# A change to a kernel

A Trainium2 kernel in raw Bass. Each change is traced through the code before it is run; then its result is given, and at the end why.

## The inputs

From the reference program:

~~~python
kernel_name = 'mk_prb_d1_jaxref_r4_2dd148'
~~~

The reference program's inputs, by name, type and shape:

~~~text
L0_attn_x: float32 [4, 1024, 256]
L0_attn_Wq: float32 [256, 256]
L0_attn_bq: float32 [256]
L0_attn_Wk: float32 [256, 256]
L0_attn_bk: float32 [256]
L0_attn_Wv: float32 [256, 256]
L0_attn_bv: float32 [256]
L0_attn_Wo: float32 [256, 256]
L0_attn_bo: float32 [256]
L0_ffn_router_w: float32 [16, 256]
L0_ffn_router_b: float32 [16]
L0_ffn_w1: float32 [1024, 256]
L0_ffn_b1: float32 [1024]
L0_ffn_w2: float32 [256, 1024]
L0_ffn_b2: float32 [256]
~~~

## The kernel

This version passes the check below. Parts that the changes do not touch are left out, as marked.

~~~python
from contextlib import ExitStack
import numpy as np
import concourse.bass as bass
from concourse import mybir
F32 = mybir.dt.float32
BF16 = mybir.dt.bfloat16
I32 = mybir.dt.int32
ALU = mybir.AluOpType
ACT = mybir.ActivationFunctionType
AX = mybir.AxisListType
P = 128
B, T, D = 4, 1024, 256
H, HD = 16, 16
F, NBLK, TOPK = 1024, 16, 4
NT = T // P
KB = D // P
FB = F // P
GH = 4
NG = H // GH
GROUPS = B * NG
HALF = 512
QTR = 256
VW = HD + 1
OW = 32
NTERM = 6
NPIECE = 3
KROWS = NTERM * HD
SROWS = KROWS + NPIECE
Q_PIECE = (0, 1, 2, 0, 1, 0)
K_PIECE = (0, 0, 0, 1, 1, 2)
BIG = 1e30
LOWEST = -3e38
EPS = 1e-5
SCALE = 1.0 / float(HD) ** 0.5
RSQRT_MAGIC = float(0x5F3759DF)
NEWTON = 3
LN_CHAIN = 3 + 3 * NEWTON
LN_STEPS = 2 * NT + LN_CHAIN
WARM = 18
UNITS = [(0, j) for j in (0, 1, 2, 3)] + [(1, j) for j in (0, 7, 1, 6, 2, 5, 3, 4)]
NU = len(UNITS)
MAXU = [(3, 0, 512), (2, 0, 384), (1, 0, 256), (0, 0, 128), (4, 0, 512), (5, 0, 512), (6, 0, 512), (7, 0, 512),
        (7, 1, 512), (6, 1, 384), (5, 1, 256), (4, 1, 128)]
HALF_OF = [i // 4 for i, c, w in MAXU]
BANKS, P_COLS, STACKS = 7, 2304, 3
MOST = 4
RUNS = ((0, 1, 2, 3), (4, 5, 6, 7), (8, 9, 10, 11))
AHEAD = NU * GH + 8
SPARE = 4000
STACK_INC = 16 * 2
Y_INC = 16 * 2
PIECES_INC = 16 * 2 * NTERM
def chain(b, r):
    return b * 4 + r - 1
def diagonal(c, j):
    return j * P >= c * HALF
def hid(b, q, *blocks):
    return [("hid", b, q, m) for m in blocks]
def ffn(b, *tiles):
    return [("ffn", b, t, part) for t in tiles for part in range(2)]
def proj(b, *halves):
    return [("proj", b, r, c) for r, c in halves]
def xnT_of(b, *pairs):
    return [("xnT", b, u) for u in pairs]
def values_of(b, *tiles):
    return [("v", b, t) for t in tiles]
def out_of(b, *pairs):
    return [("out", b, u) for u in pairs]
COST = {"hid": 2 * 4 * QTR + QTR, "ffn": FB // 2 * 4 * D, "proj": KB * 4 * HALF, "v": KB * 4 * (D + NBLK),
        "xnT": 4 * 2 * P, "unselT": NT * P, "out": 4 * 4 * D, "outl": 3 * 4 * D, "maxT": P, "bo": KB * 4 * D}
ON_S = ("xnT", "proj", "v", "hid")
FIRST = (xnT_of(0, 0, 1) + proj(0, (0, 0), (1, 0)) + xnT_of(0, 2, 3) + proj(0, (0, 1), (1, 1))
         + values_of(0, *range(NT)) + proj(0, (2, 0), (2, 1), (3, 0), (3, 1)) + [("bo",), ("unselT", 0)]
         + hid(0, 0, *range(FB)))
def after(k, works):
    return [(k, what) for what in works]
# ... lines 77 to 123 left out
def width(k):
    c, j = UNITS[k]
    return (c + 1) * HALF - max(c * HALF, j * P)
def regions():
    owner, at, over = [-4 * NU] * (P_COLS // P), [], []
    for u in range(-3 * NU, GROUPS * NU):
        w = width(u % NU) // P
        first = min(range(len(owner) - w + 1), key=lambda i: (max(owner[i:i + w]), sum(owner[i:i + w])))
        if u >= 0:
            at.append(first * P)
            over.append(max(owner[first:first + w]))
        owner[first:first + w] = [u] * w
    return at, over
PROBS_AT, PROBS_OVER = regions()
READ = {"ffn": 810, "maxT": 500, "unselT": 1500, "out": 1450, "outl": 800, "bo": 900,
        "hid": 830, "xnT": 1140, "proj": 1380, "v": 830}
CHORE = {"norm": 4900, "turn": 2900, "route": 3000, "found": 6000, "stats": 800, "variance": 1800, "guess": 1000,
         "newton": 1450}
LATE, FREED = 460, 370
SPLIT, PLACE = 1200, 16000
POOL = {"split": 3600, "sin": 5640, "cos": 5640, "add": 5640, "high": 2500, "rest": 5100, "mid": 2500,
        "low": 5100, "xn": 1580, "bias": 5700}
CHAIN = ("sin", "cos", "add", "high", "rest", "mid", "low")
RELOAD = 60000
NORMALISED = {0: 1, 3: 2, 7: 3}
def arrange():
    order, bank, before = [], {}, {}
# ... lines 151 to 158 left out
    def pool_work(ready, *works):
        pool_todo.extend((ready, what) for what in works)
    def pump():
        nonlocal pool_free
        while pool_todo and pool_free <= clock:
            able = [todo for todo in pool_todo if todo[0] <= clock]
            if not able:
                return
            todo = min(able, key=lambda todo: todo[1][0] != "split")
            pool_todo.remove(todo)
            pool.append(todo[1])
            pool_free = max(pool_free, todo[0]) + POOL[todo[1][0]]
            if todo[1][0] == "split":
                split[todo[1][1:]] = pool_free + SPLIT
    def engine_of(kind):
        return "scalar" if kind in ON_S or kind == "score" else "vector"
    def may_fill(kind):
        engine = engine_of(kind)
        held = sum(reader[i] == engine and free[i] > clock for i in range(BANKS))
        return min(free) <= clock and held < MOST
    def fill(what, columns):
        nonlocal clock
        at = min(range(BANKS), key=lambda i: free[i])
        clock = max(clock, free[at]) + columns
        if user[at] is not None:
            before[what] = user[at]
        bank[what], user[at], reader[at] = at, what, engine_of(what[0])
        return at
    def read(what, at, columns):
        engine = engine_of(what[0])
        ready[engine] = max(ready[engine], clock + LATE) + columns
        free[at] = ready[engine] + FREED
    def do_max():
        nonlocal maxed, wide
        what = maxima[maxed]
        i, c, w = MAXU[what[2] // GH]
        order.append(what)
        wide = w > P
        maxed += 1
        read(what, fill(what, w), 5 * w // 2 + (160 if i > 3 and c == 0 else 310))
        n, k = (maxed - 1) // (NU * GH), (maxed - 1) % (NU * GH) + 1
        if k in (4 * GH, NU * GH):
            pool_work(ready["vector"], ("split", n, 0 if k == 4 * GH else 1))
    def do_score(n, k, h):
        nonlocal scored, wide
        what = ("score", n, k, h)
        order.append(what)
        wide = not diagonal(*UNITS[k])
        scored += 1
        read(what, fill(what, width(k) + (P if diagonal(*UNITS[k]) else 0)), 11 * width(k) // 5 + 30)
        exps[scored] = free[bank[what]]
    def run_end():
        at = summed % NU
        return summed + sum(len(run) for run in RUNS if at in run)
    def do_norm():
        chore = next(chore for chore in chores if chore[2][0] == "norm")
        chores.remove(chore)
        chores.insert(0, (0, 0, chore[2]))
        do_chore()
# ... lines 218 to 252 left out
    def chore_ready():
        able = [chore for chore in chores if chore[0] <= clock]
        return able and (ready["vector"] <= clock or any(due <= scored for _, due, _ in able))
# ... lines 256 to 274 left out
    def turn_ready():
        return bool(to_turn) and split.get(to_turn[0], clock + 1) <= clock
    def do_turn():
        work = to_turn.pop(0)
        do_work([("maxT",) + work])
        placed[work] = ready["vector"] + PLACE
    def max_ready():
        return maxed < len(maxima) and maxed < scored + AHEAD and may_fill("max")
    def wide_max_ready():
        return max_ready() and MAXU[maxima[maxed][2] // GH][2] > P
    def score_ready(n, k):
        if k in (0, 4) and placed.get((n, k // 4), clock + 1) > clock:
            return False
        return may_fill("score")
    first = list(FIRST)
# ... lines 290 to 350 left out
    pool.extend(what for _, what in pool_todo)
    return order, bank, before, pool
LAST = ["run", "norm"] + [("outl", t) for t in range(NT // 2, NT)]
ORDER, BANK, BEFORE, POOL_ORDER = arrange()
SPLITS = {what[1:]: i for i, what in enumerate(what for what in POOL_ORDER if what[0] == "split")}
STEPS = ORDER[len(FIRST):]
S_ORDER = [what for what in ORDER if what[0] in ON_S + ("score",)]
M_ORDER = [what[:3] for what in ORDER if what[0] in READ and what[0] not in ON_S and (what[0] != "ffn" or what[3] == 1)
           or what[0] == "max"]
S_COUNT = {what: n + 1 for n, what in enumerate(S_ORDER)}
M_COUNT = {what: n + 1 for n, what in enumerate(M_ORDER)}
def block_kernel(nc, x, wqT, bq, wkT, bk, wvT, bv, woT, bo, rwT, rb, w1T, b1, w2T, b2,
                 cos_c, sin_c, ident_c, identb_c, tri_c, sel_c, term_scratch, max_scratch, y_scratch, out):
    with ExitStack() as ctx:
        def sb(name, shape, dt=F32):
            return ctx.enter_context(nc.sbuf_tensor(name, shape, dt))
        def sem(name):
            return ctx.enter_context(nc.semaphore(name))
        banks = ctx.enter_context(nc.psum_tensor("banks", [P, BANKS, HALF], F32))
        o_bank = ctx.enter_context(nc.psum_tensor("o_bank", [P, HALF], F32))
# ... lines 371 to 386 left out
        ident = sb("ident", [P, P])
# ... lines 388 to 390 left out
        sel = sb("sel", [P, FB, P], BF16)
        pieces = sb("pieces", [P, 2, NPIECE, T], BF16)
        q_st = sb("q_st", [P, STACKS, GH, T], BF16)
        k_st = sb("k_st", [P, STACKS, GH, T], BF16)
# ... lines 395 to 412 left out
        max_neg = sb("max_neg", [P, GH * 4])
        max_rest = sb("max_rest", [P, GH * 4])
        max_pc = sb("max_pc", [P, 2, P], BF16)
        max_pcT = sb("max_pcT", [NPIECE * GH * 4, 2, P], BF16)
        recip = sb("recip", [P, HALF // 32])
        stats = sb("stats", [P, NT, 6])
        mv = sb("mv", [P, NT, 2])
        rstd = sb("rstd", [P, NT])
        var = sb("var", [P, NT])
        guess = sb("guess", [P, NT], I32)
        square = sb("square", [P, NT])
        warm = sb("warm", [P, 2])
        x_in = sem("x_in")
        x_pair_in = [sem(f"x_pair_in{u}") for u in range(NT // 2 - 1)]
        acc_in = [sem("acc_in0"), sem("acc_in1")]
        ident_in = sem("ident_in")
        bqk_in = sem("bqk_in")
        bias_in = sem("bias_in")
        wqk_in, wv_in, w1_in, w2_in, wo_in = (sem(n) for n in ("wqk_in", "wv_in", "w1_in", "w2_in", "wo_in"))
        mask_in = sem("mask_in")
        rope_in = sem("rope_in")
        ones_set = sem("ones_set")
        pad_set = sem("pad_set")
        ln_step = sem("ln_step")
        xn_ready = sem("xn_ready")
        acc_ready = [sem("acc_ready0"), sem("acc_ready1")]
        s_fill = sem("s_fill")
        s_out = sem("s_out")
        m_fill = sem("m_fill")
        m_out = sem("m_out")
        dve_step = sem("dve_step")
        first_rope, first_high, first_rest, first_mid, first_low = (
            sem(n) for n in ("first_rope", "first_high", "first_rest", "first_mid", "first_low"))
        turned = sem("turned")
        rotated = sem("rotated")
        roped = sem("roped")
        high_done = sem("high_done")
# ... lines 450 to 461 left out
        wo_last_in = sem("wo_last_in")
        bv_spread = sem("bv_spread")
        normed = sem("normed")
        y_out = [sem("y_out0"), sem("y_out1")]
        y_in = [sem("y_in0"), sem("y_in1")]
        stored = [sem("stored0"), sem("stored1")]
        x_rows = x.rearrange("(b t p) d -> b p t d", p=P, t=NT)
        out_rows = out.rearrange("(b t p) d -> b p t d", p=P, t=NT)
        def rope_pair(r):
            return rope_sb[:, r % 2, 0, :], rope_sb[:, r % 2, 1, :]
        block = ctx.enter_context(nc.Block())
        @block.sync
        def _(sp):
            for u in range(NT // 2):
                t = slice(2 * u, 2 * u + 2)
                sp.dma_start(x_sb[:, t, :], x_rows[0][:, t, :]).then_inc((*x_pair_in, x_in)[u], 16)
            sp.dma_start(ident[:], ident_c).then_inc(ident_in, 16)
            sp.dma_start(wq_sb[:], wqT.rearrange("(k p) n -> p k n", p=P)).then_inc(wqk_in, 16)
            sp.dma_start(wk_sb[:], wkT.rearrange("(k p) n -> p k n", p=P)).then_inc(wqk_in, 16)
            sp.dma_start(bqk_sb[:, 0, :], bq).then_inc(bqk_in, 16)
            sp.dma_start(bqk_sb[:, 1, :], bk).then_inc(bqk_in, 16)
            sp.dma_start(cos_sb[:], cos_c).then_inc(rope_in, 16)
            sp.dma_start(sin_sb[:], sin_c).then_inc(rope_in, 16)
            sp.dma_start(wv_sb[:, :, 0:D], wvT.rearrange("(k p) n -> p k n", p=P)).then_inc(wv_in, 16)
            sp.dma_start(wv_sb[:, :, D:D + NBLK], rwT.rearrange("(k p) n -> p k n", p=P)).then_inc(wv_in, 16)
            sp.dma_start(rb_sb[:], rb.partition_broadcast(P)).then_inc(bias_in, 16)
            sp.dma_start(bo_sb[:], bo.partition_broadcast(P)).then_inc(bias_in, 16)
            sp.dma_start(b2_sb, b2.partition_broadcast(P)).then_inc(bias_in, 16)
            sp.dma_start(b1_sb[:], b1).then_inc(bias_in, 16)
# ... lines 491 to 497 left out
            def term_rows(b, r, t):
                return term_scratch[b % 2, r, :, :, t].rearrange("c d n -> (c d) n")
            def load_acc(b, h):
                if b:
                    sp.wait_ge(stored[h], b * 16)
                t = slice(h * NT // 2, (h + 1) * NT // 2)
                sp.dma_start(acc[:, t, :], x_rows[b][:, t, :]).then_inc(acc_in[h], 16)
            def load_x(b):
                sp.wait_ge(s_out, S_COUNT["xnT", b - 1, NT // 2 - 1])
                sp.dma_start(x_sb[:], x_rows[b]).then_inc(x_in, 16)
            def store_out(b, h):
                sp.wait_ge(m_out, M_COUNT["out", b, 2 * h + 1])
                t = slice(h * NT // 2, (h + 1) * NT // 2)
                sp.dma_start(out_rows[b, :, t, :], acc[:, t, :]).then_inc(stored[h], 16)
            def store_first_pieces(r):
                for piece, done in enumerate((first_high, first_mid, first_low)):
                    sp.wait_ge(done, 2 * r + 2)
                    for t in range(NTERM):
                        if (Q_PIECE, K_PIECE)[r][t] == piece:
                            sp.dma_start(term_rows(0, r, t)[0:GH * HD], pieces[0:GH * HD, r, piece, :]).then_inc(
                                first_out[r], 16)
            def store_other_pieces(r):
                for t in range(NTERM):
                    piece = (Q_PIECE, K_PIECE)[r][t]
                    sp.dma_start(term_rows(0, r, t)[GH * HD:P], pieces[GH * HD:P, r, piece, :]).then_inc(
                        pieces_out[0], 16)
            def load_first_stack():
                for qk, stack in enumerate((q_st, k_st)):
                    sp.wait_ge(first_out[qk], NTERM * 16)
                    heads = term_scratch[0, qk, 0:GH]
                    sp.dma_start(stack[0:KROWS, 0], heads.rearrange("c d t n -> (d t) c n")).then_inc(stacked[0], 16)
            def store_pieces(b, r):
                for piece, done in enumerate((high_done, mid_done, low_done)):
                    sp.wait_ge(done, chain(b, r))
                    for t in range(NTERM):
                        if (Q_PIECE, K_PIECE)[r % 2][t] == piece:
                            sp.dma_start(term_rows(b, r, t), pieces[:, r % 2, piece, :]).then_inc(
                                pieces_out[r // 2], 16)
            def load_stacks(n):
                if n >= GROUPS:
                    return
                b, g = n // NG, n % NG
                mb, at = g // 2, n % STACKS
                sp.wait_ge(pieces_out[mb], (b + 1) * PIECES_INC)
                if n >= STACKS:
                    sp.wait_ge(s_out, S_COUNT["score", n - STACKS, NU - 1, GH - 1])
                for qk, stack in enumerate((q_st, k_st)):
                    heads = term_scratch[b % 2, 2 * mb + qk, (g % 2) * GH:(g % 2 + 1) * GH]
                    sp.dma_start(stack[0:KROWS, at], heads.rearrange("c d t n -> (d t) c n")).then_inc(stacked[at], 16)
            def place_maxima(n, half):
                if n >= GROUPS:
                    return
                sp.wait_ge(m_out, M_COUNT["maxT", n, half])
                if n:
                    sp.wait_ge(max_rows[half], n * 16)
                sp.dma_start(max_scratch[half], max_pcT[:, half, :]).then_inc(max_out[half], 16)
                sp.wait_ge(max_out[half], (n + 1) * 16)
                sp.dma_start(q_st[KROWS:SROWS, n % STACKS, :, half * HALF:(half + 1) * HALF],
                             max_scratch[half].rearrange("(k c i) m -> k c (i m)", k=NPIECE, c=GH)).then_inc(
                                 max_rows[half], 16)
            def store_y(n, c):
                b = n // NG
                if b >= 2 and n % NG == 0:
                    sp.wait_ge(y_in[c], (b - 1) * Y_INC)
                sp.wait_ge(normed, 2 * n + c + 1)
                sp.dma_start(y_scratch[b % 2, n % NG, :, c * HALF:(c + 1) * HALF], o_norm[:, c, :]).then_inc(y_out[c], 16)
            def load_y(b, c, first, stop):
                sp.wait_ge(y_out[c], (b * NG + stop) * 16)
                sp.wait_ge(low_done, chain(min(b + 1, B - 1), 2))
                if b:
                    sp.wait_ge(m_fill, M_COUNT["out", b - 1, 3])
                at = first % 2 * GH * HD
                values = y_scratch[b % 2, first:stop, :, c * HALF:(c + 1) * HALF]
                values = values.rearrange("g (h v) q -> (g h) v q", h=GH)[:, 0:HD, :]
                sp.dma_start(yT[at:at + (stop - first) * GH * HD, first // 2, c * HALF:(c + 1) * HALF],
                             values).then_inc(y_in[c], 16)
            load_acc(0, 0)
            load_acc(0, 1)
            sp.wait_ge(pad_set, 2)
            for h in range(GH):
                d = (H - GH + h) * HD
                sp.dma_start(wo_last[h * OW:h * OW + HD, :], woT[d:d + HD, :]).then_inc(wo_last_in, 16)
            load_x(1)
            store_first_pieces(0)
            store_first_pieces(1)
            load_first_stack()
            store_other_pieces(0)
            store_other_pieces(1)
            load_stacks(1)
            place_maxima(0, 0)
            store_pieces(0, 2)
# ... lines 589 to 638 left out
            for u in range(2, 4):
                sp.wait_ge(m_out, M_COUNT["outl", 2 * u + 1])
                t = slice(2 * u, 2 * u + 2)
                sp.dma_start(out_rows[B - 1, :, t, :], acc[:, t, :]).then_inc(stored[1], 16)
            sp.wait_ge(stored[0], B * 16)
            sp.wait_ge(stored[1], (B + 1) * 16)
        @block.gpsimd
        def _(pool):
            def rotate(step, b, r):
                y, y2 = rope_pair(r)
                if step == "sin":
                    pool.wait_ge(turned, chain(b, r))
                    nc.gpsimd.tensor_tensor(y2, y2, sin_sb[:], ALU.mult).then_inc(rotated, 1)
                elif step == "cos":
                    nc.gpsimd.tensor_tensor(y, y, cos_sb[:], ALU.mult).then_inc(rotated, 1)
                else:
                    pool.wait_ge(rotated, chain(b, r) * 2)
                    nc.gpsimd.tensor_tensor(y, y, y2, ALU.add).then_inc(roped, 1)
            def split(step, b, r):
                y, y2 = rope_pair(r)
                high, mid, low = (pieces[:, r % 2, piece, :] for piece in range(NPIECE))
                if step == "high":
                    pool.wait_ge(roped, chain(b, r))
# ... lines 662 to 665 left out
                    else:
                        pool.wait_ge(pieces_out[1], b * PIECES_INC)
                    nc.gpsimd.tensor_copy(high, y).then_inc(high_done, 1)
                elif step == "rest":
                    pool.wait_ge(high_done, chain(b, r))
                    nc.gpsimd.tensor_tensor(y2, y, high, ALU.subtract).then_inc(rest_done, 1)
                elif step == "mid":
                    pool.wait_ge(rest_done, chain(b, r))
                    nc.gpsimd.tensor_copy(mid, y2).then_inc(mid_done, 1)
                else:
                    pool.wait_ge(mid_done, chain(b, r))
                    nc.gpsimd.tensor_tensor(low, y2, mid, ALU.subtract).then_inc(low_done, 1)
            def normalise_x(b, t):
                if t == 0:
                    pool.wait_ge(ln_step, (b + 1) * LN_STEPS + LN_CHAIN)
                nc.gpsimd.tensor_scalar(x_sb[:, t, :], x_sb[:, t, :], mv[:, t, 0:1], rstd[:, t:t + 1],
                                        ALU.subtract, ALU.mult).then_inc(xn_ready, 1)
            def split_maxima(n, half):
                if n == 0 and half == 0:
                    pool.wait_ge(pad_set, 6)
                pool.wait_ge(m_out, M_COUNT["max", n, (NU if half else 4) * GH - 1])
                if n:
                    pool.wait_ge(m_out, M_COUNT["maxT", n - 1, half])
                top = row_max[:, n % 2, half].rearrange("p h i -> p (h i)")
                done = 4 * SPLITS[n, half]
                nc.gpsimd.tensor_scalar(max_neg[:], top, -1.0, None, ALU.mult).then_inc(max_step, 1)
                pool.wait_ge(max_step, done + 1)
                high, mid, low = (max_pc[:, half, k * GH * 4:(k + 1) * GH * 4] for k in range(NPIECE))
                nc.gpsimd.tensor_copy(high, max_neg[:]).then_inc(max_step, 1)
                pool.wait_ge(max_step, done + 2)
                nc.gpsimd.tensor_tensor(max_rest[:], max_neg[:], high, ALU.subtract).then_inc(max_step, 1)
                pool.wait_ge(max_step, done + 3)
                nc.gpsimd.tensor_copy(mid, max_rest[:]).then_inc(max_step, 1)
                pool.wait_ge(max_step, done + 4)
                nc.gpsimd.tensor_tensor(low, max_rest[:], mid, ALU.subtract).then_inc(max_pcs, 1)
            def add_biases(b, h):
                t = slice(h * NT // 2, (h + 1) * NT // 2)
                pool.wait_ge(acc_in[h], b * 16 + 16)
                nc.gpsimd.tensor_tensor(acc[:, t, :], acc[:, t, :], bo_sb[:, None, :].broadcast_to([P, NT // 2, D]),
                                        ALU.add).then_inc(acc_ready[h], 1)
            nc.gpsimd.memset(unselT[:], 0.0).then_inc(ones_set, 1)
            nc.gpsimd.memset(v_sb[:, :, :, :, HD:VW], 1.0).then_inc(ones_set, 1)
            pool.wait_ge(xn_ready, NT)
            pool.wait_ge(ones_set, 2)
            nc.gpsimd.memset(k_st[KROWS:P, :, :, :], 1.0).then_inc(ones_set, 1)
            pool.wait_ge(ones_set, 3)
            pool.wait_ge(bias_in, 16 * 5)
            nc.gpsimd.tensor_copy(bv_wide, bv_sb[:, :, None].broadcast_to([P, KB, P])).then_inc(bv_spread, 1)
            pool.wait_ge(unsel_ready, 1)
            pool.wait_ge(m_out, M_COUNT["bo",])
            nc.gpsimd.tensor_tensor(bo_sb[:], bo_sb[:], b2_sb, ALU.add).then_inc(ones_set, 1)
            pool.wait_ge(ones_set, 4)
            add_biases(0, 0)
            add_biases(0, 1)
            pool.wait_ge(rope_in, 32)
            for r in (2, 3):
                for step in CHAIN[0:3]:
                    rotate(step, 0, r)
            for what in POOL_ORDER:
                if what[0] == "split":
# ... lines 726 to 735 left out
        def _(act):
            def filled(*what):
                act.wait_ge(s_fill, S_COUNT[what])
                return banks[:, BANK[what], :]
            def first_high_piece(r, c):
                half = slice(c * HALF, (c + 1) * HALF)
                y, _ = rope_pair(r)
                act.wait_ge(first_rope, 2 * r + c + 1)
                nc.scalar.activation(pieces[:, r, 0, half], y[:, half], ACT.Copy).then_inc(first_high, 1)
            def first_mid_piece(r, c):
                half = slice(c * HALF, (c + 1) * HALF)
                _, y2 = rope_pair(r)
                act.wait_ge(first_rest, 2 * r + c + 1)
                nc.scalar.activation(pieces[:, r, 1, half], y2[:, half], ACT.Copy).then_inc(first_mid, 1)
            def take_xnT(b, u):
                t = slice(2 * u * P, 2 * (u + 1) * P)
                bank = filled("xnT", b, u)
                nc.scalar.activation(xnT[:, b % 2, :, t], bank.rearrange("p (k n) -> p k n", k=KB),
                                     ACT.Copy).then_inc(s_out, 1)
# ... lines 755 to 765 left out
            def take_v(b, t):
                bank = filled("v", b, t)
                nc.scalar.activation(v_sb[:, b % 2, t, :, 0:HD], bank[:, 0:D].rearrange("p (h d) -> p h d", h=H),
                                     ACT.Copy)
                nc.scalar.activation(raw_logits[:, t, :], bank[:, D:D + NBLK], ACT.Copy).then_inc(s_out, 1)
            def hidden(b, q, m):
                if m == 0 and (b or q):
                    act.wait_ge(m_fill, M_COUNT[("ffn", b, 2 * q - 1) if q else ("ffn", b - 1, NT - 1)])
                nc.scalar.activation(hT[:, m, :], filled("hid", b, q, m)[:, 0:QTR], ACT.Relu,
                                     bias=b1_sb[:, m:m + 1]).then_inc(s_out, 1)
            def exp(n, k, h):
                c, j = UNITS[k]
                w = (c + 1) * HALF - max(c * HALF, j * P)
                u = n * NU + k
                if h == 0 and PROBS_OVER[u] >= 0:
                    act.wait_ge(pv_done, PROBS_OVER[u] + 1)
                nc.scalar.activation(probs[:, h, PROBS_AT[u]:PROBS_AT[u] + w], filled("score", n, k, h)[:, 0:w],
                                     ACT.Exp, scale=SCALE).then_inc(s_out, 1)
            def take(what):
                if what[0] == "xnT":
                    take_xnT(*what[1:])
                elif what[0] == "proj":
                    take_projection(*what[1:])
                elif what[0] == "v":
                    take_v(*what[1:])
                elif what[0] == "hid":
                    hidden(*what[1:])
            act.wait_ge(pad_set, 1)
            nc.scalar.activation(warm[:, 1:2], warm[:, 0:1], ACT.Exp)
            act.wait_ge(bqk_in, 32)
# ... lines 796 to 823 left out
        def _(pe):
            def free_bank(*what):
                if what in BEFORE:
                    if BEFORE[what] in S_COUNT:
                        pe.wait_ge(s_out, S_COUNT[BEFORE[what]])
                    else:
                        pe.wait_ge(m_out, M_COUNT[BEFORE[what]])
                return banks[:, BANK[what], :]
            def turn_x(b, u):
                pe.wait_ge(xn_ready, b * NT + 2 * u + 2)
                bank = free_bank("xnT", b, u)
                for k in range(KB):
                    for i in range(2):
                        at = (2 * k + i) * P
                        last = nc.tensor.transpose(bank[:, at:at + P], x_sb[:, 2 * u + i, k * P:(k + 1) * P], ident[:])
                last.then_inc(s_fill, 1)
            def project(b, r, c):
                mb, w = r // 2, (wq_sb, wk_sb)[r % 2]
                if r == 0:
                    pe.wait_ge(s_out, S_COUNT["xnT", b, 2 * c + 1])
                bank = free_bank("proj", b, r, c)
                for k in range(KB):
                    last = nc.tensor.matmul(bank, w[:, k, mb * P:(mb + 1) * P],
                                            xnT[:, b % 2, k, c * HALF:(c + 1) * HALF],
                                            start=(k == 0), stop=(k == KB - 1))
                last.then_inc(s_fill, 1)
            def values(b, t):
                bank = free_bank("v", b, t)
                for k in range(KB):
                    last = nc.tensor.matmul(bank[:, 0:D + NBLK], xnT[:, b % 2, k, t * P:(t + 1) * P], wv_sb[:, k, :],
                                            start=(k == 0), stop=(k == KB - 1))
                last.then_inc(s_fill, 1)
            def turn_unselected(b):
                pe.wait_ge(unsel_ready, b + 1)
                bank = free_bank("unselT", b)
                for t in range(NT):
                    last = nc.tensor.transpose(bank.bitcast(BF16)[0:NBLK, t * P:(t + 1) * P], unsel[:, t, :], identb[:])
                last.then_inc(m_fill, 1)
            def hidden(b, q, m):
                bank = free_bank("hid", b, q, m)
                tokens = slice(q * QTR, (q + 1) * QTR)
                for k in range(KB):
                    nc.tensor.matmul(bank[:, 0:QTR], w1_sb[:, k, m * P:(m + 1) * P], xnT[:, b % 2, k, tokens],
                                     start=(k == 0), stop=False)
                if q == 0 and m == 0:
                    pe.wait_ge(m_out, M_COUNT["unselT", b])
                nc.tensor.matmul(bank[:, 0:QTR], sel[:, m, :], unselT[:, tokens], start=False,
                                 stop=True).then_inc(s_fill, 1)
            def ffn_tile(b, t, part):
                bank = free_bank("ffn", b, t) if part == 0 else banks[:, BANK["ffn", b, t], :]
                for m in range(part * FB // 2, (part + 1) * FB // 2):
                    if t % 2 == 0:
                        pe.wait_ge(s_out, S_COUNT["hid", b, t // 2, m])
                    last = nc.tensor.matmul(bank[:, 0:D], hT[:, m, t % 2 * P:(t % 2 + 1) * P], w2_sb[:, m, :],
                                            start=(m == 0), stop=(m == FB - 1))
                if part == 1:
                    last.then_inc(m_fill, 1)
            def max_unit(n, k, h):
                at = n % STACKS
                if k == 0 and h == 0:
                    pe.wait_ge(stacked[at], (n // STACKS + 1) * STACK_INC)
                i, c, w = MAXU[k]
                bank = free_bank("max", n, k * GH + h)
                nc.tensor.matmul(bank[:, 0:w], q_st[0:KROWS, at, h, i * P:(i + 1) * P],
                                 k_st[0:KROWS, at, h, c * HALF:c * HALF + w], start=True, stop=True).then_inc(m_fill, 1)
            def turn_maxima(n, half):
                pe.wait_ge(max_pcs, 2 * n + half + 1)
                bank = free_bank("maxT", n, half)
                nc.tensor.matmul(bank[:, 0:P], max_pc[:, half, :], identb[:], start=True, stop=True).then_inc(m_fill, 1)
            def biases():
                pe.wait_ge(wo_in, 16)
                pe.wait_ge(bv_spread, 1)
                bank = free_bank("bo")
                for k in range(KB):
                    last = nc.tensor.matmul(bank[:, 0:D], bv_wide[:, k, :], wo_sb[:, k, :], start=(k == 0),
                                            stop=(k == KB - 1))
                last.then_inc(m_fill, 1)
            def out_tiles(b, u):
                if u % 2 == 0:
                    pe.wait_ge(y_in[u // 2], (b + 1) * Y_INC)
                bank = free_bank("out", b, u)
                for i in range(2):
                    t = 2 * u + i
                    for k in range(KB):
                        last = nc.tensor.matmul(bank[:, i * D:(i + 1) * D], yT[:, k, t * P:(t + 1) * P],
                                                wo_sb[:, k, :], start=(k == 0), stop=(k == KB - 1))
                last.then_inc(m_fill, 1)
            def last_out_rest(t):
                if t == NT // 2:
                    pe.wait_ge(y_in[1], B * Y_INC)
                bank = free_bank("outl", t)
                tokens = slice(t * P, (t + 1) * P)
                nc.tensor.matmul(bank[:, 0:D], yT[:, 0, tokens], wo_sb[:, 0, :], start=True, stop=False)
                nc.tensor.matmul(bank[:, 0:D], yT[0:P // 2, 1, tokens], wo_sb[0:P // 2, 1, :], start=False, stop=False)
            def last_out(t):
                i = t - NT // 2
                if i == 0:
                    pe.wait_ge(wo_last_in, 16 * GH)
                if i % 2 == 0:
                    pe.wait_ge(normed, 2 * GROUPS + i // 2)
                nc.tensor.matmul(banks[:, BANK["outl", t], 0:D], o_norm[:, 1, i * P:(i + 1) * P], wo_last[:], start=False,
                                 stop=True).then_inc(m_fill, 1)
            def score(n, k, h):
                c, j = UNITS[k]
                at = n % STACKS
                q0 = max(c * HALF, j * P)
                w = (c + 1) * HALF - q0
                if j == 0 and h == 0:
                    pe.wait_ge(max_rows[c], (n + 1) * 16)
                bank = free_bank("score", n, k, h)
                last = nc.tensor.matmul(bank[:, 0:w], k_st[0:SROWS, at, h, j * P:(j + 1) * P],
                                        q_st[0:SROWS, at, h, q0:q0 + w], start=True, stop=not diagonal(c, j))
                if diagonal(c, j):
                    last = nc.tensor.matmul(bank[:, 0:P], tri_k, identb[:], start=False, stop=True)
                last.then_inc(s_fill, 1)
            def pv(u):
                n, k = u // NU, u % NU
                b, g = n // NG, n % NG
                c, j = UNITS[k]
                q0 = max(c * HALF, j * P) - c * HALF
                pe.wait_ge(s_out, S_COUNT["score", n, k, GH - 1])
                if j == 0 and (n or c):
                    pe.wait_ge(normed, 2 * n + c)
                for h in range(GH):
                    last = nc.tensor.matmul(o_bank[h * OW:h * OW + VW, q0:HALF], v_sb[:, b % 2, j, g * GH + h, :],
                                            probs[:, h, PROBS_AT[u]:PROBS_AT[u] + HALF - q0], start=(j == 0),
                                            stop=(k in (3, NU - 1)), tile_position=(0, h * OW))
                last.then_inc(pv_done, 1)
            def work(what):
                if what[0] == "xnT":
                    turn_x(*what[1:])
                elif what[0] == "proj":
                    project(*what[1:])
                elif what[0] == "v":
                    values(*what[1:])
                elif what[0] == "unselT":
                    turn_unselected(*what[1:])
                elif what[0] == "hid":
                    hidden(*what[1:])
                elif what[0] == "ffn":
                    ffn_tile(*what[1:])
                elif what[0] == "maxT":
                    turn_maxima(*what[1:])
                elif what[0] == "bo":
                    biases()
                elif what[0] == "out":
                    out_tiles(*what[1:])
            pe.wait_ge(ident_in, 16)
            for _ in range(WARM):
                nc.tensor.transpose(banks[:, BANKS - 1, 0:P], ident[:], ident[:])
            for what in FIRST:
                if what == ("proj", 0, 0, 0):
                    pe.wait_ge(wqk_in, 32)
                if what == ("v", 0, 0):
                    pe.wait_ge(wv_in, 32)
                if what == ("unselT", 0):
                    pe.wait_ge(mask_in, 48)
                if what == ("hid", 0, 0, 0):
                    pe.wait_ge(w1_in, 16)
                work(what)
            pe.wait_ge(ones_set, 3)
            for what in STEPS:
                if what == ("ffn", 0, 0, 0):
                    pe.wait_ge(w2_in, 16)
                if what == ("pv", 0):
                    pe.wait_ge(pad_set, 6)
                if what[0] == "score":
                    score(*what[1:])
                elif what[0] == "max":
                    max_unit(what[1], what[2] // GH, what[2] % GH)
                elif what[0] == "pv":
                    pv(what[1])
                elif what[0] != "outl":
                    work(what)
            for t in range(NT // 2, NT):
                last_out_rest(t)
            for t in range(NT // 2, NT):
                last_out(t)
        @block.vector
        def _(dve):
            ln_steps = [0]
            steps = [0]
            def filled(*what):
                dve.wait_ge(m_fill, M_COUNT[what])
                return banks[:, BANK[what], :]
            def link(ins):
                steps[0] += 1
                ins.then_inc(dve_step, 1)
                dve.wait_ge(dve_step, steps[0])
            def ln_link(ins):
                ln_steps[0] += 1
                ins.then_inc(ln_step, 1)
                dve.wait_ge(ln_step, ln_steps[0])
            def ln_stats(b, *tiles):
                for t in tiles:
                    if b == 0 and t % 2 == 0:
                        dve.wait_ge((*x_pair_in, x_in)[t // 2], 16)
                    elif b and t == 0:
                        dve.wait_ge(x_in, b * 16 + 16)
                    ln_steps[0] += 1
                    nc.vector.bn_stats(stats[:, t, :], x_sb[:, t, :]).then_inc(ln_step, 1)
            def ln_variance(first, stop):
                dve.wait_ge(ln_step, ln_steps[0])
                for t in range(first, stop):
                    ln_steps[0] += 1
                    nc.vector.bn_aggr(mv[:, t, :], stats[:, t, :]).then_inc(ln_step, 1)
                dve.wait_ge(ln_step, ln_steps[0])
                ln_link(nc.vector.tensor_scalar(var[:, first:stop], mv[:, first:stop, 1], EPS, None, ALU.add))
            def ln_guess(first, stop):
                t = slice(first, stop)
                ln_link(nc.vector.tensor_scalar(guess[:, t], var[:, t].bitcast(I32), 1, None, ALU.logical_shift_right))
                ln_link(nc.vector.tensor_scalar(rstd[:, t].bitcast(I32), guess[:, t], -1.0, RSQRT_MAGIC,
                                                ALU.mult, ALU.add))
            def ln_newton(first, stop):
                t = slice(first, stop)
                ln_link(nc.vector.tensor_tensor(square[:, t], rstd[:, t], rstd[:, t], ALU.mult))
                ln_link(nc.vector.scalar_tensor_tensor(square[:, t], square[:, t], -0.5, var[:, t], ALU.mult, ALU.mult))
                ln_link(nc.vector.scalar_tensor_tensor(rstd[:, t], square[:, t], 1.5, rstd[:, t], ALU.add, ALU.mult))
            def ln_factors(first, stop):
                ln_variance(first, stop)
                ln_guess(first, stop)
                for _ in range(NEWTON):
                    ln_newton(first, stop)
            def ln_apply(*tiles):
                for t in tiles:
                    nc.vector.tensor_scalar(x_sb[:, t, :], x_sb[:, t, :], mv[:, t, 0:1], rstd[:, t:t + 1],
                                            ALU.subtract, ALU.mult).then_inc(xn_ready, 1)
            def turn_halves(b, r):
                y, y2 = rope_pair(r)
                if b:
                    dve.wait_ge(low_done, chain(b, r - 2))
                dve.wait_ge(s_out, S_COUNT["proj", b, r, 1])
                nc.vector.stream_shuffle(y2, y, [p ^ (HD // 2) for p in range(32)]).then_inc(turned, 1)
            def first_rotation(r, c):
                half = slice(c * HALF, (c + 1) * HALF)
                y, y2 = (x[:, half] for x in rope_pair(r))
                dve.wait_ge(s_out, S_COUNT["proj", 0, r, c])
                link(nc.vector.stream_shuffle(y2, y, [p ^ (HD // 2) for p in range(32)]))
                nc.vector.tensor_tensor(y2, y2, sin_sb[:, half], ALU.mult)
                link(nc.vector.tensor_tensor(y, y, cos_sb[:, half], ALU.mult))
                nc.vector.tensor_tensor(y, y, y2, ALU.add).then_inc(first_rope, 1)
            def first_remainder(r, c):
                half = slice(c * HALF, (c + 1) * HALF)
                y, y2 = (x[:, half] for x in rope_pair(r))
                dve.wait_ge(first_high, 2 * r + c + 1)
                nc.vector.tensor_tensor(y2, y, pieces[:, r, 0, half], ALU.subtract).then_inc(first_rest, 1)
            def first_low_piece(r, c):
                half = slice(c * HALF, (c + 1) * HALF)
                _, y2 = rope_pair(r)
                dve.wait_ge(first_mid, 2 * r + c + 1)
                nc.vector.tensor_tensor(pieces[:, r, 2, half], y2[:, half], pieces[:, r, 1, half],
                                        ALU.subtract).then_inc(first_low, 1)
            def route_logits(b):
                dve.wait_ge(s_out, S_COUNT["v", b, NT - 1])
                link(nc.vector.tensor_tensor(logits[:, :, 0:NBLK], raw_logits[:],
                                             rb_sb[:, None, :].broadcast_to([P, NT, NBLK]), ALU.add))
                for t in range(NT):
                    last = nc.vector.max(top8[:, t, :], logits[:, t, 0:NBLK])
                link(last)
            def route_top():
                link(nc.vector.tensor_copy(top4[:, :, 0:TOPK], top8[:, :, 0:TOPK]))
                for t in range(NT):
                    last = nc.vector.match_replace(marked[:, t, :], top4[:, t, :], logits[:, t, :], -LOWEST)
                link(last)
                nc.vector.tensor_tensor(unsel[:], marked[:, :, 0:NBLK], logits[:, :, 0:NBLK],
                                        ALU.is_equal).then_inc(unsel_ready, 1)
            def take_unselected(b):
                bank = filled("unselT", b)
                if b == 0:
                    dve.wait_ge(ones_set, 1)
                nc.vector.tensor_copy(unselT[0:NBLK, :], bank.bitcast(BF16)[0:NBLK, :]).then_inc(m_out, 1)
            def max_unit(n, k, h):
                i, c, w = MAXU[k]
                half, at = i // 4, i % 4
                if c == 1:
                    dve.wait_ge(m_out, M_COUNT["max", n, (4 + at) * GH + h])
                bank = filled("max", n, k * GH + h)
                to = row_max[:, n % 2, half, h, at:at + 1]
# ... lines 1102 to 1108 left out
            def copy_maxima(n, half):
                bank = filled("maxT", n, half)
                if n:
                    dve.wait_ge(max_out[half], n * 16)
                nc.vector.tensor_copy(max_pcT[:, half, :], bank[0:NPIECE * GH * 4, 0:P]).then_inc(m_out, 1)
            def add_ffn(b, t):
                bank = filled("ffn", b, t)
                dve.wait_ge(acc_ready[t // 4], b + 1)
                nc.vector.tensor_tensor(acc[:, t, :], acc[:, t, :], bank[:, 0:D], ALU.add).then_inc(m_out, 1)
            def take_biases():
                bank = filled("bo")
                nc.vector.tensor_tensor(bo_sb[:], bo_sb[:], bank[:, 0:D], ALU.add).then_inc(m_out, 1)
            def normalise(n, c):
                dve.wait_ge(pv_done, n * NU + (NU if c else 4))
                if n == 0 and c == 0:
                    dve.wait_ge(ones_set, 4)
                link(nc.vector.transpose(o_bank[:], o_bank[:]))
                heads = o_bank[:].rearrange("p (q v) -> p q v", v=OW)
# ... lines 1127 to 1129 left out
                if n:
                    dve.wait_ge(y_out[c], n * 16)
                nc.vector.transpose(o_norm[:, c, :], o_bank[:]).then_inc(normed, 1)
            def normalise_last():
                n = GROUPS - 1
                dve.wait_ge(pv_done, GROUPS * NU)
                link(nc.vector.transpose(o_bank[:], o_bank[:]))
                heads = o_bank[:].rearrange("p (q v) -> p q v", v=OW)
                link(nc.vector.reciprocal(recip[:], heads[:, :, HD]))
                dve.wait_ge(y_out[1], n * 16)
                for part in range(2):
                    q = slice(part * QTR // OW, (part + 1) * QTR // OW)
                    link(nc.vector.tensor_tensor(heads[:, q, 0:HD], heads[:, q, 0:HD],
                                                 recip[:, q, None].broadcast_to([P, QTR // OW, HD]), ALU.mult))
                    q = slice(part * QTR, (part + 1) * QTR)
                    nc.vector.transpose(o_norm[:, 1, q], o_bank[:, q]).then_inc(normed, 1)
            def add_last_out(t):
                bank = filled("outl", t)
                if t % 2 == 0:
                    dve.wait_ge(m_out, M_COUNT["ffn", B - 1, t + 1])
                nc.vector.tensor_tensor(acc[:, t, :], acc[:, t, :], bank[:, 0:D], ALU.add).then_inc(m_out, 1)
            def add_out(b, u):
                bank = filled("out", b, u)
                if u % 2 == 0:
                    dve.wait_ge(m_out, M_COUNT["ffn", b, 2 * u + 3])
                nc.vector.tensor_tensor(acc[:, 2 * u:2 * u + 2, :], acc[:, 2 * u:2 * u + 2, :],
                                        bank.rearrange("p (i n) -> p i n", i=2), ALU.add).then_inc(m_out, 1)
            def take(what):
# ... lines 1158 to 1160 left out
                    add_ffn(*what[1:])
                elif what[0] == "maxT":
                    copy_maxima(*what[1:])
                elif what == ("norm", GROUPS - 1, 1):
                    normalise_last()
                elif what[0] == "norm":
                    normalise(*what[1:])
                elif what[0] == "outl":
                    add_last_out(*what[1:])
                elif what[0] == "out":
                    add_out(*what[1:])
            nc.vector.memset(warm[:], 0.0).then_inc(pad_set, 1)
            nc.vector.memset(wo_last[:], 0.0).then_inc(pad_set, 1)
            nc.vector.memset(logits[:], LOWEST).then_inc(pad_set, 1)
            nc.vector.memset(top4[:], LOWEST).then_inc(pad_set, 1)
            nc.vector.memset(max_pc[:], 0.0).then_inc(pad_set, 1)
            nc.vector.memset(o_bank[:], 0.0).then_inc(pad_set, 1)
            for first in (0, NT // 2):
                tiles = range(first, first + NT // 2)
                ln_stats(0, *tiles)
                ln_factors(first, first + NT // 2)
                ln_apply(*tiles)
            dve.wait_ge(rope_in, 32)
            first_rotation(0, 0)
            first_rotation(0, 1)
            first_remainder(0, 0)
            first_rotation(1, 0)
            first_remainder(0, 1)
            first_low_piece(0, 0)
            first_rotation(1, 1)
            first_low_piece(0, 1)
            first_remainder(1, 0)
            first_remainder(1, 1)
            first_low_piece(1, 0)
            first_low_piece(1, 1)
            dve.wait_ge(pad_set, 6)
            dve.wait_ge(bias_in, 16 * 5)
            route_logits(0)
            route_top()
            take_biases()
            take_unselected(0)
            turn_halves(0, 2)
            turn_halves(0, 3)
            dve.wait_ge(mask_in, 48)
            for what in STEPS:
                if what[0] == "max":
                    max_unit(what[1], what[2] // GH, what[2] % GH)
                elif what[0] == "stats":
# ... lines 1209 to 1211 left out
                elif what[0] == "guess":
                    ln_guess(0, NT)
                elif what[0] == "newton":
                    ln_newton(0, NT)
                elif what[0] == "turn":
                    turn_halves(*what[1:])
# ... lines 1218 to 1241 left out
def kernel(**inputs):
# ... lines 1243 to 1255 left out
    args = [nc.dram_tensor(k, v.shape, mybir.dt.from_np(v.dtype), kind="ExternalInput").ap()
            for k, v in arrays.items()]
    pieces = nc.dram_tensor("term_scratch", [2, 4, P // HD, HD, NTERM, T], BF16, kind="Internal").ap()
    values = nc.dram_tensor("y_scratch", [2, NG, P, T], F32, kind="Internal").ap()
    scratch = nc.dram_tensor("max_scratch", [2, NPIECE * GH * 4, P], BF16, kind="Internal").ap()
    out = nc.dram_tensor("out", [B * T, D], F32, kind="ExternalOutput").ap()
# ... lines 1262 to 1265 left out
~~~

## The check

Each version is built for the chip and then run in the instruction-level simulator with its race detector on. The run must end, and the outputs must be finite and agree with the reference within bounds. A version can fail by a data race, a semaphore race, a deadlock, NaN or inf, wrong values, a read of memory that it has not written, or a refusal by the build. The simulator fills memory that was never written with NaN and refuses most reads of bytes that still belong to an earlier tile.

## Change 1, to the kernel above

~~~diff
--- before.py
+++ after.py
@@ -36,8 +36,9 @@
 NEWTON = 3
 LN_CHAIN = 3 + 3 * NEWTON
 LN_STEPS = 2 * NT + LN_CHAIN
-WARM = 18
-UNITS = [(0, j) for j in (0, 1, 2, 3)] + [(1, j) for j in (0, 7, 1, 6, 2, 5, 3, 4)]
+FIRST_STEPS = 2 * NT + 2
+WARM = 15
+UNITS = [(c, j) for c in range(2) for j in range(NT) if j * P < (c + 1) * HALF]
 NU = len(UNITS)
 MAXU = [(3, 0, 512), (2, 0, 384), (1, 0, 256), (0, 0, 128), (4, 0, 512), (5, 0, 512), (6, 0, 512), (7, 0, 512),
         (7, 1, 512), (6, 1, 384), (5, 1, 256), (4, 1, 128)]
@@ -422,6 +423,7 @@
         guess = sb("guess", [P, NT], I32)
         square = sb("square", [P, NT])
         warm = sb("warm", [P, 2])
+        half = sb("half", [P, NT // 2])
         x_in = sem("x_in")
         x_pair_in = [sem(f"x_pair_in{u}") for u in range(NT // 2 - 1)]
         acc_in = [sem("acc_in0"), sem("acc_in1")]
@@ -434,6 +436,7 @@
         ones_set = sem("ones_set")
         pad_set = sem("pad_set")
         ln_step = sem("ln_step")
+        rstd_ready = sem("rstd_ready")
         xn_ready = sem("xn_ready")
         acc_ready = [sem("acc_ready0"), sem("acc_ready1")]
         s_fill = sem("s_fill")
@@ -475,7 +478,8 @@
             for u in range(NT // 2):
                 t = slice(2 * u, 2 * u + 2)
                 sp.dma_start(x_sb[:, t, :], x_rows[0][:, t, :]).then_inc((*x_pair_in, x_in)[u], 16)
-            sp.dma_start(ident[:], ident_c).then_inc(ident_in, 16)
+                if u == 1:
+                    sp.dma_start(ident[:], ident_c).then_inc(ident_in, 16)
             sp.dma_start(wq_sb[:], wqT.rearrange("(k p) n -> p k n", p=P)).then_inc(wqk_in, 16)
             sp.dma_start(wk_sb[:], wkT.rearrange("(k p) n -> p k n", p=P)).then_inc(wqk_in, 16)
             sp.dma_start(bqk_sb[:, 0, :], bq).then_inc(bqk_in, 16)
@@ -573,7 +577,7 @@
                              values).then_inc(y_in[c], 16)
             load_acc(0, 0)
             load_acc(0, 1)
-            sp.wait_ge(pad_set, 2)
+            sp.wait_ge(pad_set, 4)
             for h in range(GH):
                 d = (H - GH + h) * HD
                 sp.dma_start(wo_last[h * OW:h * OW + HD, :], woT[d:d + HD, :]).then_inc(wo_last_in, 16)
@@ -677,12 +681,12 @@
                     nc.gpsimd.tensor_tensor(low, y2, mid, ALU.subtract).then_inc(low_done, 1)
             def normalise_x(b, t):
                 if t == 0:
-                    pool.wait_ge(ln_step, (b + 1) * LN_STEPS + LN_CHAIN)
+                    pool.wait_ge(ln_step, FIRST_STEPS + b * LN_STEPS)
                 nc.gpsimd.tensor_scalar(x_sb[:, t, :], x_sb[:, t, :], mv[:, t, 0:1], rstd[:, t:t + 1],
                                         ALU.subtract, ALU.mult).then_inc(xn_ready, 1)
             def split_maxima(n, half):
                 if n == 0 and half == 0:
-                    pool.wait_ge(pad_set, 6)
+                    pool.wait_ge(pad_set, 8)
                 pool.wait_ge(m_out, M_COUNT["max", n, (NU if half else 4) * GH - 1])
                 if n:
                     pool.wait_ge(m_out, M_COUNT["maxT", n - 1, half])
@@ -705,6 +709,11 @@
                                         ALU.add).then_inc(acc_ready[h], 1)
             nc.gpsimd.memset(unselT[:], 0.0).then_inc(ones_set, 1)
             nc.gpsimd.memset(v_sb[:, :, :, :, HD:VW], 1.0).then_inc(ones_set, 1)
+            pool.wait_ge(pad_set, 3)
+            for i in range(2):
+                t = slice(i * NT // 2, (i + 1) * NT // 2)
+                pool.wait_ge(ln_step, (i + 1) * (NT + 1))
+                nc.gpsimd.tensor_tensor(rstd[:, t], var[:, t], half[:], ALU.pow).then_inc(rstd_ready, 1)
             pool.wait_ge(xn_ready, NT)
             pool.wait_ge(ones_set, 2)
             nc.gpsimd.memset(k_st[KROWS:P, :, :, :], 1.0).then_inc(ones_set, 1)
@@ -947,7 +956,7 @@
                 for h in range(GH):
                     last = nc.tensor.matmul(o_bank[h * OW:h * OW + VW, q0:HALF], v_sb[:, b % 2, j, g * GH + h, :],
                                             probs[:, h, PROBS_AT[u]:PROBS_AT[u] + HALF - q0], start=(j == 0),
-                                            stop=(k in (3, NU - 1)), tile_position=(0, h * OW))
+                                            stop=(j == 4 * c + 3), tile_position=(0, h * OW))
                 last.then_inc(pv_done, 1)
             def work(what):
                 if what[0] == "xnT":
@@ -968,9 +977,10 @@
                     biases()
                 elif what[0] == "out":
                     out_tiles(*what[1:])
+            pe.wait_ge(pad_set, 2)
+            for _ in range(WARM):
+                nc.tensor.matmul(banks[:, BANKS - 1, :], pieces[:, 0, 0, 0:P], pieces[:, 0, 0, 0:HALF], start=True, stop=True)
             pe.wait_ge(ident_in, 16)
-            for _ in range(WARM):
-                nc.tensor.transpose(banks[:, BANKS - 1, 0:P], ident[:], ident[:])
             for what in FIRST:
                 if what == ("proj", 0, 0, 0):
                     pe.wait_ge(wqk_in, 32)
@@ -986,7 +996,7 @@
                 if what == ("ffn", 0, 0, 0):
                     pe.wait_ge(w2_in, 16)
                 if what == ("pv", 0):
-                    pe.wait_ge(pad_set, 6)
+                    pe.wait_ge(pad_set, 8)
                 if what[0] == "score":
                     score(*what[1:])
                 elif what[0] == "max":
@@ -1041,9 +1051,7 @@
                 ln_link(nc.vector.scalar_tensor_tensor(rstd[:, t], square[:, t], 1.5, rstd[:, t], ALU.add, ALU.mult))
             def ln_factors(first, stop):
                 ln_variance(first, stop)
-                ln_guess(first, stop)
-                for _ in range(NEWTON):
-                    ln_newton(first, stop)
+                dve.wait_ge(rstd_ready, stop // (NT // 2))
             def ln_apply(*tiles):
                 for t in tiles:
                     nc.vector.tensor_scalar(x_sb[:, t, :], x_sb[:, t, :], mv[:, t, 0:1], rstd[:, t:t + 1],
@@ -1170,6 +1178,8 @@
                 elif what[0] == "out":
                     add_out(*what[1:])
             nc.vector.memset(warm[:], 0.0).then_inc(pad_set, 1)
+            nc.vector.memset(pieces[:, 0, 0, 0:HALF], 1.0).then_inc(pad_set, 1)
+            nc.vector.memset(half[:], -0.5).then_inc(pad_set, 1)
             nc.vector.memset(wo_last[:], 0.0).then_inc(pad_set, 1)
             nc.vector.memset(logits[:], LOWEST).then_inc(pad_set, 1)
             nc.vector.memset(top4[:], LOWEST).then_inc(pad_set, 1)
@@ -1193,7 +1203,7 @@
             first_remainder(1, 1)
             first_low_piece(1, 0)
             first_low_piece(1, 1)
-            dve.wait_ge(pad_set, 6)
+            dve.wait_ge(pad_set, 8)
             dve.wait_ge(bias_in, 16 * 5)
             route_logits(0)
             route_top()
~~~

### Trace

1. The diff, hunk by hunk.
 - Constants: adds `FIRST_STEPS = 2 * NT + 2` (18), sets `WARM` to 15, and puts `UNITS` in ascending j. This touches `PROBS_AT`, `PROBS_OVER` and the schedule.
 - Adds the SBUF tensor `half` [P, 4] F32 and the semaphore `rstd_ready`.
 - Sync: the `ident` load is issued after the second x pair, and the `wo_last` wait on `pad_set` goes from 2 to 4.
 - Pool: `normalise_x` waits on a new `ln_step` value, `split_maxima` waits for 8, and two `pow` instructions write `rstd`.
 - PE: `stop` in `pv`, the warm-up (matmuls on `pieces` into bank 6), and `pad_set` 8 before `pv` 0.
 - Vector: `ln_factors` loses its guess and Newton steps for a wait, two memsets are added, and a wait goes from 6 to 8.

2. `pad_set` numbering. The vector memsets now run `warm` 1, `pieces` 2, `half` 3, `wo_last` 4, `logits` 5, `top4` 6, `max_pc` 7, `o_bank` 8.
 - ACT's printed wait of 1 still covers `warm`, and PE's 2 covers `pieces`.
 - Pool's 3 covers `half`, and sync's 4 covers `wo_last`.
 - The waits of 8 in `split_maxima`, before `pv` 0 and before `route_logits` cover `max_pc`, `o_bank`, `logits` and `top4`.
 - Only the vector queue increments it, and the Trainium skill describes that engine's queue as strict FIFO, so each count names one prefix. Closed.

3. `ln_step` in the first block. For `first = 0`, four `bn_stats` bring it to 4, four `bn_aggr` to 8, and the `EPS` addition through `ln_link` to 9. The vector engine then stops at `rstd_ready` >= 4 // 4 = 1.
 - Pool at i = 0 waits for 1 * (8 + 1) = 9, so `var[:, 0:4]` is complete. It increments `rstd_ready` to 1 and the vector engine applies tiles 0 to 3.
 - In the second half the counter goes 13, 17, 18. Pool waits for 18 and the vector engine for 8 // 4 = 2.
 - Could the vector engine pass 9 early and blur the wait? It cannot issue the second half's stats until `dve.wait_ge(rstd_ready, stop // (NT // 2))` clears. Counts agree.

4. `ln_step` in later batches. A batch gives 8 + 8 + 1 + 2 + 9 = 28 = `LN_STEPS`. For b = 1 the target is 18 + 28 = 46, for b = 2 it is 74, for b = 3 it is 102.
 - The old expression gave 28 + 12 + 28 = 68 for b = 1, when the first block made 40. The new first block makes 18, and 18 + 28 = 46 matches.
 - The Python counter `ln_steps[0]` follows the same increments. Closed by `FIRST_STEPS + b * LN_STEPS`.

5. Does Pool deadlock against the vector engine? Before the new loop Pool runs two memsets with no wait, then waits for `pad_set` 3. The vector engine needs only the x loads to reach 9 and Pool's `pow` to go on. Pool's later `xn_ready >= NT` sits after both `pow`s, so the second half's `rstd` is not held behind it. No cycle.

6. Is the `pow` legal, and who owns its bytes? Operands are `rstd[:, t]`, `var[:, t]` and `half[:]`, all F32 SBUF, [P, 4] each, with no PSUM.
 - The exponent is -0.5 from the memset, so the result is 1/sqrt(var + EPS), the quantity that the guess and Newton steps approximated.
 - The Trainium skill does not say which ALU functions Pool's `tensor_tensor` has, so nothing printed refuses it. This is a residual risk.
 - Later vector writes of `var` and `rstd` for b = 1 come after the vector engine passed `rstd_ready` 2, so Pool's reads and writes are behind them.

7. Does the name `half` collide? `first_high_piece`, `split_maxima`, `copy_maxima` and `max_unit` bind their own `half`, but inside nested functions. The memset and the `pow` stand in the engine functions' bodies, where the printed lines bind `t`, `first`, `tiles` and `what` only. Parts of those bodies are left out; the printed lines leave the closure name intact.

8. Warm-up matmuls. The stationary operand is `pieces[:, 0, 0, 0:P]`, 128 bf16 columns. The moving operand is 512 columns, and the output [128, 512] F32 is exactly one bank (bank 6). The bytes 0:HALF are set by the memset, and `pe.wait_ge(pad_set, 2)` precedes.
 - Can ACT's `first_high_piece(0, 0)` overwrite these bytes while PE still reads? ACT waits for `first_rope`, which follows `s_out` of `proj` 0,0, which follows `s_fill` on PE's later matmul. The Trainium skill states that matmuls start and complete in program order, so all 15 have ended. The same chain orders the memset before ACT's write.
 - The first real fill of bank 6 is a later PE write with its own start. No reader touches the bank before that fill's semaphore.

9. Moved `ident` load. `ident_in` still gets one increment of 16, inside the branch `u == 1`, and PE waits for 16 before the first transpose in `turn_x`. The warm-up no longer reads `ident`, so the wait after it is late enough.

10. `pv` start and stop under the new order. Units are k = 0..3 with j = 0..3 for c = 0, then k = 4..11 with j = 0..7 for c = 1.
 - `start` at j = 0 covers all 512 columns (q0 = 0). `j == 4 * c + 3` is k = 3 for c = 0 and k = 11 for c = 1, the same ks as before.
 - Unit k = 11 writes only columns 384:512, but earlier units accumulated the rest, and c = 0 already ended on a 128-column unit. `normalise` is released at `n * NU + 4` and `n * NU + 12`. The half boundaries and the k = 0, 4 tests for j = 0 still hold.

11. Probability regions, run by hand over 18 blocks with widths 4, 3, 2, 1, 4, 4, 4, 4, 4, 3, 2, 1.
 - In steady state k0 sits at blocks 0-3 (over the previous group's k6), k1 at 4-6 (k7), k2 at 7-8 (k8), k3 at 9 (k8), k4 at 10-13 (k9), k5 at 14-17 (k11).
 - Then k6 at 0-3 (k0), k7 at 4-7 (k2), k8 at 8-11 (k4), k9 at 12-14 (k5), k10 at 15-16 (k5), k11 at 17 (k5).
 - Does any unit need the pv of a unit in its own run? The runs are 0-3, 4-7, 8-11. k6 and k7 lean on run 0, k8 to k11 on run 1, and run 0 on the previous group's runs. None does.

12. Could ACT's `pv_done` wait lock with PE's bank waits? The shortest distance is 4 units (k8 over k4, k9 over k5). The old order's second group also put k0 over the previous k8, distance 4, so this tightness is not new. `do_run` and its conditions are left out, so the exact position of each pv cannot be written down. `exp` waits only at h = 0 and always for an earlier run; the score fill limit is `held < MOST`, four banks of seven.

13. Other users of `UNITS`. `width`, `exp`, `score` and `pv` derive c, j and w from the same list, and `diagonal` still selects c = 0, j = 0..3 and c = 1, j = 4..7. `MAXU` and the split counts do not read it.

14. Weighing. The counts, ownership and bank use all close. The riskiest new access is Pool's `rstd` write, closed by `dve.wait_ge(rstd_ready, stop // (NT // 2))`. What remains is the legality of `pow` on Pool and a schedule cycle in unseen lines. The forecast is a pass.

Verdict before the run: it passes the check (chance of passing: 84 in 100).

### Result

The version passed the check.

## Why change 1 passed

A near version read memory that it had not written, or went out of bounds:

~~~text
RuntimeError: Attempt to read data for sbuf tensor rstd (id: 51) accessed memory that's uninitialized
~~~

From that version to this one (the hunks that bear on the fault; 5 others are left out):

~~~diff
--- before.py
+++ after.py
@@ -37,5 +37,6 @@
 LN_CHAIN = 3 + 3 * NEWTON
 LN_STEPS = 2 * NT + LN_CHAIN
-WARM = 18
+FIRST_STEPS = 2 * NT + 2
+WARM = 15
 UNITS = [(c, j) for c in range(2) for j in range(NT) if j * P < (c + 1) * HALF]
 NU = len(UNITS)
@@ -423,4 +424,5 @@
         square = sb("square", [P, NT])
         warm = sb("warm", [P, 2])
+        half = sb("half", [P, NT // 2])
         x_in = sem("x_in")
         x_pair_in = [sem(f"x_pair_in{u}") for u in range(NT // 2 - 1)]
@@ -435,4 +437,5 @@
         pad_set = sem("pad_set")
         ln_step = sem("ln_step")
+        rstd_ready = sem("rstd_ready")
         xn_ready = sem("xn_ready")
         acc_ready = [sem("acc_ready0"), sem("acc_ready1")]
@@ -676,14 +680,12 @@
                     pool.wait_ge(mid_done, chain(b, r))
                     nc.gpsimd.tensor_tensor(low, y2, mid, ALU.subtract).then_inc(low_done, 1)
-            def powx():
-                nc.gpsimd.tensor_tensor(rstd[:, 0:4], var[:, 0:4], var[:, 4:8], ALU.pow).then_inc(bv_spread, 1)
             def normalise_x(b, t):
                 if t == 0:
-                    pool.wait_ge(ln_step, (b + 1) * LN_STEPS + LN_CHAIN)
+                    pool.wait_ge(ln_step, FIRST_STEPS + b * LN_STEPS)
                 nc.gpsimd.tensor_scalar(x_sb[:, t, :], x_sb[:, t, :], mv[:, t, 0:1], rstd[:, t:t + 1],
                                         ALU.subtract, ALU.mult).then_inc(xn_ready, 1)
             def split_maxima(n, half):
                 if n == 0 and half == 0:
-                    pool.wait_ge(pad_set, 6)
+                    pool.wait_ge(pad_set, 8)
                 pool.wait_ge(m_out, M_COUNT["max", n, (NU if half else 4) * GH - 1])
                 if n:
@@ -708,4 +710,9 @@
             nc.gpsimd.memset(unselT[:], 0.0).then_inc(ones_set, 1)
             nc.gpsimd.memset(v_sb[:, :, :, :, HD:VW], 1.0).then_inc(ones_set, 1)
+            pool.wait_ge(pad_set, 3)
+            for i in range(2):
+                t = slice(i * NT // 2, (i + 1) * NT // 2)
+                pool.wait_ge(ln_step, (i + 1) * (NT + 1))
+                nc.gpsimd.tensor_tensor(rstd[:, t], var[:, t], half[:], ALU.pow).then_inc(rstd_ready, 1)
             pool.wait_ge(xn_ready, NT)
             pool.wait_ge(ones_set, 2)
@@ -713,5 +720,4 @@
             pool.wait_ge(ones_set, 3)
             pool.wait_ge(bias_in, 16 * 5)
-            powx()
             nc.gpsimd.tensor_copy(bv_wide, bv_sb[:, :, None].broadcast_to([P, KB, P])).then_inc(bv_spread, 1)
             pool.wait_ge(unsel_ready, 1)
@@ -1045,5 +1052,5 @@
             def ln_factors(first, stop):
                 ln_variance(first, stop)
-                pass
+                dve.wait_ge(rstd_ready, stop // (NT // 2))
             def ln_apply(*tiles):
                 for t in tiles:
@@ -1172,4 +1179,6 @@
                     add_out(*what[1:])
             nc.vector.memset(warm[:], 0.0).then_inc(pad_set, 1)
+            nc.vector.memset(pieces[:, 0, 0, 0:HALF], 1.0).then_inc(pad_set, 1)
+            nc.vector.memset(half[:], -0.5).then_inc(pad_set, 1)
             nc.vector.memset(wo_last[:], 0.0).then_inc(pad_set, 1)
             nc.vector.memset(logits[:], LOWEST).then_inc(pad_set, 1)
~~~

The change could most easily have broken at `rstd` in the first block. `ln_factors` no longer calls `ln_guess` and `ln_newton`, so the vector engine no longer writes it. Pool does, with `tensor_tensor(rstd[:, t], var[:, t], half[:], ALU.pow).then_inc(rstd_ready, 1)`, after `ln_step` 9 for tiles 0 to 3 and 18 for tiles 4 to 7. `half` is set by a memset behind `pad_set` 3. `dve.wait_ge(rstd_ready, stop // (NT // 2))` holds `ln_apply` until 1, then 2. The deciding rule comes from the code: the bytes must be written and signalled before `ln_apply` reads them.

The near version had `pass` in that place. Its only `pow` was `powx()`, which stands after `pool.wait_ge(xn_ready, NT)`, and `xn_ready` is raised by the very instructions that read `rstd`. The message names an uninitialised read of `rstd`; the reader is likely the first `ln_apply`, since no earlier printed instruction touches that tensor.

The near version also kept the wait `(b + 1) * LN_STEPS + LN_CHAIN`, 68 for b = 1, while its counter would stand at 18 + 28 = 46. A hang there is likely, not run. `FIRST_STEPS + b * LN_STEPS` gives 46.

The trace in hindsight. Steps 3 and 5 decided it: counts 9 and 18, and both `pow` instructions ahead of `xn_ready`. Step 4's 46, 74 and 102 recount correctly, as do the regions in step 11.

Step 7 is false at "bind `t`, `first`, `tiles` and `what` only": the printed bodies also bind `i`, `r`, `step`, `ln_steps` and `steps`. None is `half`, so its conclusion stands.

Step 13 is false at "the split counts do not read it": `SPLITS` comes from `POOL_ORDER`, which `arrange()` builds with `width(k)` from `UNITS`. It is recomputed with the order.

The pass settles, for the build and simulator, `pow` on Pool (step 6) and the schedule in step 12, which rested on the left-out `do_run`. It does not settle the chip.

To carry over. When a computation moves to another engine, check that its result is written and signalled before the first reader, that the producer waits on nothing that reader raises, and that every later absolute count on the shortened semaphore is recomputed.
